# A change to a kernel

A Trainium2 kernel in raw Bass. Each change is traced through the code before it is run; then its result is given, and at the end why.

## The inputs

The reference program's inputs, by name, type and shape:

~~~text
x: float32 [2, 256, 64, 64]
L0_conv_gn_weight: float32 [256]
L0_conv_gn_bias: float32 [256]
L0_conv_qkv_weight: float32 [768, 256]
L0_conv_qkv_bias: float32 [768]
L0_conv_proj_weight: float32 [256, 256]
L0_conv_proj_bias: float32 [256]
L1_conv_gamma0: float32 [256]
L1_conv_beta0: float32 [256]
L1_conv_w0: float32 [256, 256, 3, 3]
L1_conv_gamma1: float32 [256]
L1_conv_beta1: float32 [256]
L1_conv_w1: float32 [256, 256, 3, 3]
~~~

## The kernel

This version passes the check below. Parts that the changes do not touch are left out, as marked.

~~~python
from contextlib import ExitStack
import numpy as np
import concourse.bass as bass
from concourse import mybir
ALU = mybir.AluOpType
ACT = mybir.ActivationFunctionType
F32 = mybir.dt.float32
F16 = mybir.dt.float16
AX = mybir.AxisListType
RMAX = bass.bass_isa.ReduceOp.max
P = 128
B, C, H, W = 2, 256, 64, 64
CB = C // P
HEADS = 4
HD = C // HEADS
GROUPS = 32
N = H * W
TB = 512
NB = N // TB
KT = N // P
QT = TB // P
UNITS = QT * NB
PBUF = 7
TAPS = 9
PW = W + 2
CR = 2 * TB // W
CT = CR * W
BLOCKS = H // CR
EPS = 1e-5
GN_EPS = BN_EPS = EPS
SHIFT = 32768.0
RANGE = 4096.0
GN_MAX = float(np.sqrt(C // GROUPS * N))
BN_MAX = float(np.sqrt(B * N))
GW, GB, QKVB, PB, BN0, BN1 = 0, 2, 4, 10, 12, 16
NPAR = 20
IDENT, GAVG, MASK = 0, P, 2 * P
NCONST = 2 * P + QT
BLOCKS_A = 2 * B * NB
XS = 4
HS = 3
XRANGE = 64.0
PER_BATCH = 2 * (NB - XS) + NB
LEAD = 3
LAG = 4
SUMS_AT = LAG
OUTPUT_AT = LAG - 1
NEGATE_AT = KT - 1 - LEAD
HALF_AT = KT - 4
ROWS_AT = KT - 2
def units_of(qb, kt):
    at = (qb + 1) * UNITS + kt + LEAD
    return [(at // UNITS, at % UNITS)] if at < NB * UNITS else []
def values_after(first, kt):
    if first:
        return [0] if kt == LAG - 1 else [kt - LAG] if kt > LAG else []
    if kt == LAG:
        return []
    return [kt - LAG] if kt < LAG else [kt - LAG - 1] if kt < KT - 1 else [kt - LAG - 1, kt - LAG]
def first_units(kb):
    return [(0, t * NB + kb) for t in range(QT)]
AHEAD = [(1, u) for u in range(LEAD)]
FIRST_UNITS = [unit for kb in range(NB) for unit in first_units(kb)]
STAGE_UNITS = FIRST_UNITS + AHEAD
VISITS = ([(2, 2, 1, 2, 2)] + [(0, 0, 1, 2, 2)] * 3 + [(0, 0, 0, 2, 2)] * 2 +
          [(0, 0, 0, 0, 2), (0, 0, 0, 0, 1)])
STAGE_ROWS = 2
def visit_units(step, visit):
    start = sum(map(sum, VISITS[:step])) + sum(VISITS[step][:visit])
    return STAGE_UNITS[start:start + VISITS[step][visit]]
def raw_load(b, hp, n):
    return b * PER_BATCH + hp * (NB - XS) + n - XS
def residual_load(b, n):
    return b * PER_BATCH + 2 * (NB - XS) + n
def unit_places():
    order = list(STAGE_UNITS)
    for qb in range(NB):
        for kt in range(KT):
            order += units_of(qb, kt)
    return {unit: i for i, unit in enumerate(order)}
PLACE = unit_places()
PAIR_UNITS = NB * UNITS
assert len(PLACE) == PAIR_UNITS
DVE_HALVES = list(range(13, 27))
LAST_HALVES = list(range(2, KT))
NP = 8
DIVIDE_AT = {LAG + 1 + part: part for part in range(NP)}
PS = TB // NP
SPLIT_AT = 16
LAST_BANKS = (5, 1, 2, 0)
def score_bank(it, kt, h):
    if it % NB == NB - 1:
        return LAST_BANKS[(2 * kt + h) % 4]
    return (2 * (it % NB * KT + kt) + h) % 3
def banks_free(it, kt):
    def user(i):
        return score_bank(it // NB * NB + i // (2 * KT), i // 2 % KT, i % 2)
    i = 2 * (it % NB * KT + kt)
    wanted = (user(i), user(i + 1))
    before = [j + 1 for j in range(max(i - 8, 0), i) if user(j) in wanted]
    return 2 * KT * (it // NB * NB) + max(before) if before else 0
def halves(it):
    return LAST_HALVES if it % NB == NB - 1 else DVE_HALVES
def sums_left(it):
    return it % (2 * NB) != 0
def halves_until(it, kt):
    return sum(len(halves(i)) for i in range(it)) + sum(t <= kt for t in halves(it))
class Shared:
    pass
def build(nc, x, qkv_t, proj_t, w0_t, w1_t, par_d, const_d, out):
    x1_d = nc.dram_tensor("x1_scratch", (B, CB, P, N), F32, kind="Internal").ap()
    with ExitStack() as top:
        def sem(name):
            return top.enter_context(nc.semaphore(name))
        def sb(stack, name, shape, dt=F32):
            return stack.enter_context(nc.sbuf_tensor(name, shape, dt))
        ps = top.enter_context(nc.psum_tensor("ps", [P, 8, TB], F32))
        ps_s = ps[:, 0:4, :].rearrange("p (s h) n -> p s h n", s=2)
        ps_max = ps[:, 4:6, :]
        ps_o = ps[:, 6, :]
        ps_misc = ps[:, 7, :]
        par = sb(top, "par", [P, NPAR])
        const = sb(top, "const", [P, NCONST])
        signs0 = sb(top, "signs0", [P, CB, TAPS, C], F16)
        wf = sb(top, "wf", [P, TAPS * C])
        wsum = sb(top, "wsum", [P, 2, CB])
        wmid = sb(top, "wmid", [P, CB, 2, 3, C], F16)
        wscale = sb(top, "wscale", [P, 3, CB])
        y_tile = sb(top, "y_tile", [P, 2, CB, TB])
# ... lines 130 to 141 left out
        x_in = [sem("x_in0"), sem("x_in1")]
        y_out = [sem("y_out0"), sem("y_out1")]
        pv_done = sem("pv_done")
        w_staged = sem("w_staged")
        wf_in, sign_done, wsum_ready = sem("wf_in"), sem("sign_done"), sem("wsum_ready")
        wmid_step = sem("wmid_step")
        g = Shared()
        g.ps, g.ps_s, g.ps_max, g.ps_o, g.ps_misc, g.par, g.const = ps, ps_s, ps_max, ps_o, ps_misc, par, const
        g.signs0, g.wf, g.wsum, g.y_tile, g.wmid, g.wmid_step = signs0, wf, wsum, y_tile, wmid, wmid_step
        g.y_out, g.w_staged, g.wf_in, g.sign_done, g.wsum_ready = y_out, w_staged, wf_in, sign_done, wsum_ready
        g.proj_w, g.ones, g.gn_a, g.gn_b, g.bound, g.fscale = proj_w, ones, gn_a, gn_b, bound, fscale
        g.exp_scale, g.qk_bias, g.proj_bias, g.bn_st, g.xt = exp_scale, qk_bias, proj_bias, bn_st, xt
        g.wscale = wscale
        g.x_used, g.x_in, g.pv_done = x_used, x_in, pv_done
        with ExitStack() as first:
            g.own = [slice(0, HD), slice(HD, P)]
            g.shift = sb(first, "shift", [P, P], F16)
            g.m_rows = sb(first, "m_rows", [P, 2, TB], F16)
            g.wst = sb(first, "wst", [P, CB, 3, P])
            g.y32 = sb(first, "y32", [P, 2, 2, TB])
            g.xn = sb(first, "xn", [P, XS, CB, TB])
            g.xn_in = [sem(f"xn_in{s}") for s in range(XS)]
            prologue(nc, x, qkv_t, proj_t, w0_t, par_d, const_d, g)
            attention(nc, x, qkv_t, w0_t, x1_d, g)
        convolutions(nc, x1_d, w1_t, out, g)
def middle_weights(nc, pool, g, signs, wmid, l, c):
    pool.wait_ge(g.sign_done, l * CB + c + 1)
    g0, g1, g2 = (signs[:, c, 3 * i:3 * (i + 1), :] for i in range(3))
    plus, minus = wmid[:, c, 0], wmid[:, c, 1]
    base = (l * CB + c) * 3
    nc.gpsimd.tensor_tensor(minus, g0, g2, ALU.add).then_inc(g.wmid_step, 1)
    pool.wait_ge(g.wmid_step, base + 1)
    nc.gpsimd.tensor_tensor(plus, minus, g1, ALU.add).then_inc(g.wmid_step, 1)
    pool.wait_ge(g.wmid_step, base + 2)
    nc.gpsimd.tensor_tensor(minus, minus, g1, ALU.subtract).then_inc(g.wmid_step, 1)
def sign_weights(nc, act, g, signs, layer, c):
    act.wait_ge(g.wf_in, 16 * (c + (layer * CB + 1)))
    nc.scalar.activation(signs[:, bass.ds(c, 1)].rearrange("p c t o -> p (c t o)"), g.wf[:],
                         ACT.Sign).then_inc(g.sign_done, 1)
    act.wait_ge(g.sign_done, c + (layer * CB + 1))
    nc.scalar.activation(g.wf[:], g.wf[:], ACT.Abs,
                         accum_out=g.wsum[:, layer, bass.ds(c, 1)]).then_inc(g.wsum_ready, 1)
def prologue(nc, x, qkv_t, proj_t, w0_t, par_d, const_d, g):
    par, const, ones = g.par, g.const, g.ones
    with ExitStack() as ctx:
        def sem(name):
            return ctx.enter_context(nc.semaphore(name))
        def sb(name, shape, dt=F32):
            return ctx.enter_context(nc.sbuf_tensor(name, shape, dt))
# ... lines 191 to 213 left out
        loc_ready, bound_ready = sem("loc_ready"), sem("bound_ready")
        pool_set = sem("pool_set")
        small_mm, gmean_mm, gdev_mm = sem("small_mm"), sem("gmean_mm"), sem("gdev_mm")
        block = ctx.enter_context(nc.Block())
        @block.sync
        def _(sp):
            for i in range(B * CB):
                sp.dma_start(xf[:, i, :], x[i // CB, i % CB]).then_inc(xf_in[i], 16)
            for s in range(XS):
                sp.dma_start(g.xn[:, s], x[0, :, :, s * TB:(s + 1) * TB].rearrange("c p n -> p c n")).then_inc(
                    g.xn_in[s], 16)
                if s == 1:
                    sp.dma_start(g.wst[:].rearrange("p c j o -> p (c j o)"), qkv_t[0]).then_inc(g.w_staged, 16)
            sp.dma_start(g.wf[:], w0_t[0]).then_inc(g.wf_in, 16)
        @block.scalar
        def _(act):
            act.dma_start(par[:], par_d).then_inc(par_in, 16)
            act.dma_start(wq[:].rearrange("p h c j o -> p h (c j o)"),
                          qkv_t.rearrange("h p n -> p h n")).then_inc(wq_in, 16)
            act.dma_start(g.proj_w[:], proj_t.rearrange("c p o -> p c o")).then_inc(proj_in, 16)
            act.dma_start(const[:], const_d).then_inc(const_in, 16)
            act.wait_ge(wq_in, 16)
            nc.scalar.activation(wq_abs[:], wq[:], ACT.Abs).then_inc(wq_abs_ready, 1)
            act.wait_ge(var_ready, 1)
            nc.scalar.activation(std[:], var[:], ACT.Sqrt).then_inc(std_ready, 1)
            act.wait_ge(std_ready, 1)
            nc.scalar.activation(spare[:], std[:], ACT.Exp, scale=-1.0)
        @block.gpsimd
        def _(pool):
            nc.gpsimd.memset(ones[:], 1.0).then_inc(pool_set, 1)
            pool.wait_ge(pool_set, 1)
            nc.gpsimd.memset(g.m_rows[:], 0.0).then_inc(pool_set, 1)
            nc.gpsimd.memset(g.shift[:], 0.0).then_inc(pool_set, 1)
            pool.wait_ge(pool_set, 3)
            for h in range(2):
                s0 = g.own[h].start
                nc.gpsimd.memset(g.shift[s0:s0 + QT, :], SHIFT).then_inc(pool_set, 1)
            pool.wait_ge(pool_set, 5)
            pool.wait_ge(loc_ready, 1)
            nc.gpsimd.partition_all_reduce(g.bound[:], loc[:], P, RMAX).then_inc(bound_ready, 1)
        @block.tensor
        def _(pe):
            mm = nc.tensor.matmul
            pe.wait_ge(wq_abs_ready, 1)
            pe.wait_ge(xnb_ready, 1)
            for j in range(2):
                for hp in range(2):
                    for c in range(CB):
                        mm(g.ps_misc[:, 2 * j + hp:2 * j + hp + 1], wq_abs[:, hp, c, j, :], xnb[:, c:c + 1],
                           start=(c == 0), stop=(c == CB - 1))
            pe.wait_ge(proj_in, 16)
            for m in range(CB):
                for c in range(CB):
                    last = mm(g.ps_misc[:, 4 + m:5 + m], g.proj_w[:, c, m * P:(m + 1) * P],
                              par[:, QKVB + 4 + c:QKVB + 5 + c], start=(c == 0), stop=(c == CB - 1))
            last.then_inc(small_mm, 1)
            pe.wait_ge(const_in, 16)
            pe.wait_ge(mv_ready, 1)
            mm(g.ps[:, 1, 0:2 * B * CB], const[:, GAVG:GAVG + P], mv[:].rearrange("p a b -> p (a b)"),
               start=True, stop=True).then_inc(gmean_mm, 1)
            pe.wait_ge(dev_ready, 1)
            mm(g.ps[:, 2, 0:B * CB], const[:, GAVG:GAVG + P], dev[:], start=True, stop=True).then_inc(gdev_mm, 1)
            pe.sem_inc(g.pv_done, 1)
        @block.vector
        def _(dve):
            steps = [0]
            def step(ins):
                steps[0] += 1
                ins.then_inc(small, 1)
                dve.wait_ge(small, steps[0])
            v = nc.vector
            dve.wait_ge(par_in, 16)
            step(v.scalar_tensor_tensor(out=apar[:], in0=par[:], scalar=-1.0, in1=par[:], op0=ALU.mult, op1=ALU.max))
            step(v.scalar_tensor_tensor(out=xnb[:], in0=apar[:, GW:GW + 2], scalar=GN_MAX, in1=apar[:, GB:GB + 2],
                                        op0=ALU.mult, op1=ALU.add))
            step(v.tensor_scalar(xnb[:], xnb[:], 1e-20, None, ALU.max))
            step(v.reciprocal(rx[:], xnb[:]))
            v.tensor_scalar(rx[:], rx[:], XRANGE, None, ALU.mult).then_inc(xnb_ready, 1)
            dve.wait_ge(xnb_ready, 1)
            bn = apar[:, BN0:BN0 + 8].rearrange("p (l k c) -> p l k c", l=2, k=2)
            step(v.scalar_tensor_tensor(out=cbound[:], in0=bn[:, :, 0, :], scalar=BN_MAX, in1=bn[:, :, 1, :],
                                        op0=ALU.mult, op1=ALU.add))
            def stats(i):
                dve.wait_ge(xf_in[i], 16)
                for n in range(NB):
                    last = v.bn_stats(gn_st[:, i, n, :], xf[:, i, n * TB:(n + 1) * TB])
                step(last)
                return v.bn_aggr(mv[:, i, :], gn_st[:, i].rearrange("p n s -> p (n s)"))
# ... lines 302 to 304 left out
            dve.wait_ge(small_mm, 1)
            step(v.tensor_tensor(qkb[:], g.ps_misc[:, 0:4], apar[:, QKVB:QKVB + 4], ALU.add))
            step(v.tensor_tensor(g.proj_bias[:], g.ps_misc[:, 4:6], par[:, PB:PB + 2], ALU.add))
            step(v.tensor_reduce(loc[:, 0:2], qkb[:].rearrange("p (j h) -> p j h", j=2), AX.X, ALU.max))
            v.tensor_reduce(loc[:, 2:4], cbound[:], AX.X, ALU.max).then_inc(loc_ready, 1)
            dve.wait_ge(gmean_mm, 1)
            step(v.tensor_copy(mvg[:].rearrange("p a b -> p (a b)"), g.ps[:, 1, 0:2 * B * CB]))
            step(v.tensor_tensor(tmp[:], mv[:, :, 0], mvg[:, :, 0], ALU.subtract))
            v.tensor_tensor(dev[:], tmp[:], tmp[:], ALU.mult).then_inc(dev_ready, 1)
            dve.wait_ge(bound_ready, 1)
            step(v.tensor_scalar(g.bound[:], g.bound[:], 1e-6, None, ALU.max))
            step(v.reciprocal(rb[:], g.bound[:]))
            step(v.tensor_scalar(g.fscale[:], rb[:], RANGE, None, ALU.mult))
            step(v.tensor_scalar(g.exp_scale[:], g.bound[:, 0:1], g.bound[:, 1:2], 1.0 / (RANGE * RANGE * HD ** 0.5),
                                 ALU.mult, ALU.mult))
            step(v.tensor_scalar(g.qk_bias[:, 0:2], par[:, QKVB:QKVB + 2], g.fscale[:, 0:1], None, ALU.mult))
            step(v.tensor_scalar(g.qk_bias[:, 2:4], par[:, QKVB + 2:QKVB + 4], g.fscale[:, 1:2], None, ALU.mult))
            for j in range(2):
                step(v.tensor_scalar(g.wscale[:, j], xnb[:], g.fscale[:, j:j + 1], 1.0 / XRANGE, ALU.mult, ALU.mult))
            step(v.tensor_scalar(g.wscale[:, 2], xnb[:], 1.0 / XRANGE, None, ALU.mult))
            dve.wait_ge(gdev_mm, 1)
            v.scalar_tensor_tensor(out=var[:], in0=g.ps[:, 2, 0:B * CB], scalar=GN_EPS, in1=mvg[:, :, 1],
                                   op0=ALU.add, op1=ALU.add).then_inc(var_ready, 1)
            dve.wait_ge(std_ready, 1)
            step(v.reciprocal(var[:], std[:]))
            for b in range(B):
                s = slice(b * CB, (b + 1) * CB)
                step(v.tensor_tensor(g.gn_a[:, s], var[:, s], par[:, GW:GW + 2], ALU.mult))
                step(v.tensor_tensor(tmp[:, s], mvg[:, s, 0], g.gn_a[:, s], ALU.mult))
                step(v.tensor_tensor(g.gn_b[:, s], par[:, GB:GB + 2], tmp[:, s], ALU.subtract))
                step(v.tensor_tensor(g.gn_a[:, s], g.gn_a[:, s], rx[:], ALU.mult))
                step(v.tensor_tensor(g.gn_b[:, s], g.gn_b[:, s], rx[:], ALU.mult))
            dve.sem_inc(g.x_used, 2)
def attention(nc, x, qkv_t, w0_t, x1_d, g):
    xt, y32, wst, x1t = g.xt, g.y32, g.wst, g.y_tile
    own, xn, shift, m_rows = g.own, g.xn, g.shift, g.m_rows
    ident = g.const[:, IDENT:IDENT + P]
    mask = g.const[:, MASK:MASK + QT].unsqueeze(2).to_broadcast([P, QT, P])
    with ExitStack() as ctx:
        def sem(name):
            return ctx.enter_context(nc.semaphore(name))
        def sb(name, shape, dt=F32):
            return ctx.enter_context(nc.sbuf_tensor(name, shape, dt))
        w_hi, w_lo = (sb(n, [P, CB, 2, P], F16) for n in ("w_hi", "w_lo"))
        x_hi, x_lo = (sb(n, [P, HS, CB, TB], F16) for n in ("x_hi", "x_lo"))
        k_hi, k_lo, q_hi, q_lo = (sb(n, [P, N], F16) for n in ("k_hi", "k_lo", "q_hi", "q_lo"))
        vals = sb("vals", [P, KT, P])
        prob = sb("prob", [P, PBUF, 2 * TB])
        acc_pool = sb("acc_pool", [P, 2, 2 * TB])
        half_sum = g.y_tile[:, 1, CB - 1]
        o_raw = sb("o_raw", [P, TB])
        o_all = sb("o_all", [P, CB, N])
        m_part = sb("m_part", [P, 2, 2, UNITS])
        m_max = sb("m_max", [P, 2 * QT])
        m_neg = sb("m_neg", [P, 2 * QT], F16)
        ident16 = sb("ident16", [P, P], F16)
        max_pair = [g.ps_max, g.ps[:, 6:8, :]]
        o_upper = g.ps[:, 3, :]
        def acc_dve(it):
            return g.ps[:, 4, :] if it % NB == NB - 1 else g.ps_misc
        xn_ready = [sem(f"xn_ready{c}") for c in range(CB)]
        w_scaled, w_hi_ready, w_lo_ready = sem("w_scaled"), sem("w_hi_ready"), sem("w_lo_ready")
        x_hi_ready, x_lo_ready = sem("x_hi_ready"), sem("x_lo_ready")
        q_done, k_done, v_done = sem("q_done"), sem("k_done"), sem("v_done")
        yq_ready, yk_ready = sem("yq_ready"), sem("yk_ready")
        q_hi_ready, k_hi_ready = sem("q_hi_ready"), sem("k_hi_ready")
        qlo_done, klo_done = sem("qlo_done"), sem("klo_done")
        v_copied = sem("v_copied")
        s_ready = sem("s_ready")
        exp_done = sem("exp_done")
        dve_add, pool_add = sem("dve_add"), sem("pool_add")
        tot_ready = sem("tot_ready")
        sum_ready = sem("sum_ready")
        o_copied = sem("o_copied")
        o_summed = sem("o_summed")
        half_copied = sem("half_copied")
        rec_ready = sem("rec_ready")
        norm_done = sem("norm_done")
        mx_ready, mx_used = sem("mx_ready"), sem("mx_used")
        m_max_done = sem("m_max_done")
        m_neg_ready = sem("m_neg_ready")
        ident_ready = sem("ident_ready")
        m_rows_ready = sem("m_rows_ready")
        m_rows_done = sem("m_rows_done")
        out_ready = sem("out_ready")
        x1_ready = sem("x1_ready")
        x1_used = sem("x1_used")
        block = ctx.enter_context(nc.Block())
        def cols(i, n=TB):
            return bass.ds(i * n, n)
        @block.sync
        def _(sp):
            def load(b, n, i):
                sp.wait_ge(g.x_used, i + 1)
                sp.dma_start(xt[:, n % 2], x[b, :, :, n * TB:(n + 1) * TB].rearrange("c p n -> p c n")).then_inc(
                    g.x_in[n % 2], 16)
            def store(b, n):
                sp.wait_ge(x1_ready, (b * NB + n + 3) * CB)
                sp.dma_start(x1_d[b, :, :, n * TB:(n + 1) * TB].rearrange("c p n -> p c n"), x1t[:, n % 2]).then_inc(
                    g.y_out[n % 2], 16)
            for b in range(B):
                for hp in range(2):
# ... lines 407 to 409 left out
                    if pair < B * 2 - 1:
# ... lines 411 to 413 left out
                        for s in range(XS):
                            sp.dma_start(xn[:, s], x[(pair + 1) // 2, :, :, s * TB:(s + 1) * TB].rearrange(
                                "c p n -> p c n")).then_inc(g.xn_in[s], 16)
                for n in range(NB):
# ... lines 418 to 420 left out
                for n in range(NB - 2, NB):
                    store(b, n)
        @block.gpsimd
        def _(pool):
            def split_q(it0, kb):
                if kb == 0:
                    pool.wait_ge(g.pv_done, 1 + it0 * KT)
                pool.wait_ge(q_hi_ready, it0 + kb + 1)
                pool.wait_ge(yq_ready, it0 + kb + 1)
                nc.gpsimd.tensor_tensor(q_lo[:, cols(kb)], y32[:, kb % 2, 0], q_hi[:, cols(kb)],
                                        ALU.subtract).then_inc(qlo_done, 1)
            def split_k(it0, kb):
                if kb == 0:
                    pool.wait_ge(g.pv_done, 1 + it0 * KT)
                pool.wait_ge(k_hi_ready, it0 + kb + 1)
                pool.wait_ge(yk_ready, it0 + kb + 1)
                nc.gpsimd.tensor_tensor(k_lo[:, cols(kb)], y32[:, kb % 2, 1], k_hi[:, cols(kb)],
                                        ALU.subtract).then_inc(klo_done, 1)
            def normalize_input(b, hp, n):
                it0, i = (b * 2 + hp) * NB, raw_load(b, hp, n)
                pool.wait_ge(g.x_in[n % 2], 16 * (i // 2 + 1))
                pool.wait_ge(v_done, it0 + n - XS + 1)
                c = CB - 1
                nc.gpsimd.tensor_scalar(xn[:, n % XS, c], xt[:, n % 2, c], g.gn_a[:, b * CB + c:b * CB + c + 1],
                                        g.gn_b[:, b * CB + c:b * CB + c + 1],
                                        ALU.mult, ALU.add).then_inc(xn_ready[c], 1)
                for c in range(CB):
                    pool.wait_ge(xn_ready[c], it0 + n + 1)
                pool.wait_ge(g.x_used, i + 2)
                pool.sem_inc(g.x_used, 1)
            def split_x(it0, n):
                pool.wait_ge(x_hi_ready, (it0 + n + 1) * CB)
                pool.wait_ge(x_lo_ready, (it0 + n) * CB)
                nc.gpsimd.tensor_tensor(x_lo[:, n % HS], xn[:, n % XS], x_hi[:, n % HS],
                                        ALU.subtract).then_inc(x_lo_ready, CB)
            def sums(it):
                acc = acc_pool[:, it % 2]
                for kt in range(KT):
# ... lines 459 to 463 left out
                    if kt == 1:
                        if it >= 2:
                            pool.wait_ge(sum_ready, it - 1)
                        nc.gpsimd.tensor_tensor(acc, prob[:, (n - 1) % PBUF], tile, ALU.add).then_inc(pool_add, 2)
                        continue
                    pool.wait_ge(pool_add, n)
                    part = slice(TB, 2 * TB) if kt in halves(it) else slice(0, 2 * TB)
                    nc.gpsimd.tensor_tensor(acc[:, part], acc[:, part], tile[:, part], ALU.add).then_inc(pool_add, 1)
                pool.wait_ge(pool_add, (it + 1) * KT)
                pool.wait_ge(half_copied, it + 1)
                nc.gpsimd.tensor_tensor(acc[:, 0:TB], acc[:, 0:TB], half_sum, ALU.add).then_inc(tot_ready, 1)
            pool.sem_inc(qlo_done, 2)
            pool.sem_inc(klo_done, 2)
# ... lines 477 to 498 left out
        def _(act):
            def evacuate_q(hp, it0, kb):
                act.wait_ge(q_done, it0 + kb + 1)
                nc.scalar.activation(q_hi[:, cols(kb)], g.ps[:, 1], ACT.Identity, bias=g.qk_bias[:, hp:hp + 1]).then_inc(q_hi_ready, 1)
                act.wait_ge(qlo_done, 1 + it0 + kb)
                nc.scalar.activation(y32[:, kb % 2, 0], g.ps[:, 1], ACT.Identity, bias=g.qk_bias[:, hp:hp + 1]).then_inc(yq_ready, 1)
            def evacuate_k(hp, it0, kb):
                act.wait_ge(k_done, it0 + kb + 1)
                nc.scalar.activation(k_hi[:, cols(kb)], g.ps[:, 0], ACT.Identity, bias=g.qk_bias[:, 2 + hp:3 + hp]).then_inc(k_hi_ready, 1)
                act.wait_ge(klo_done, 1 + it0 + kb)
                nc.scalar.activation(y32[:, kb % 2, 1], g.ps[:, 0], ACT.Identity, bias=g.qk_bias[:, 2 + hp:3 + hp]).then_inc(yk_ready, 1)
            def copy_v(it0, kb):
                act.wait_ge(v_done, it0 + kb + 1)
                nc.scalar.activation(vals[:, kb * QT:(kb + 1) * QT, :],
                                     g.ps[:, 2 + kb % 2].rearrange("p (t d) -> p t d", t=QT),
                                     ACT.Copy).then_inc(v_copied, 1)
            def softmax(it, first, last, weights_after, input_after):
                for kt in range(KT):
                    n = it * KT + kt
# ... lines 518 to 545 left out
            def copy_half(it):
                act.wait_ge(dve_add, halves_until(it, KT - 1))
                if it:
                    act.wait_ge(tot_ready, it)
                act.wait_ge(g.y_out[1], 16 + 16 * (it // (2 * NB)) * (NB // 2))
                nc.scalar.activation(half_sum, acc_dve(it), ACT.Copy).then_inc(half_copied, 1)
            def copy_output(it):
                act.wait_ge(g.pv_done, 1 + (it + 1) * KT)
                act.wait_ge(norm_done, (it + 1) * NP)
                nc.scalar.activation(o_raw[:], g.ps_o, ACT.Copy).then_inc(o_copied, 1)
            def scale_weights(pair, c, j):
                act.wait_ge(g.w_staged, 16 * (pair + 1))
                nc.scalar.activation(wst[:, c, j], wst[:, c, j], ACT.Copy,
                                     scale=g.wscale[:, j, c:c + 1]).then_inc(w_scaled, 1)
            def split_weights(pair):
                act.wait_ge(w_scaled, 3 * CB * (pair + 1))
                nc.scalar.activation(w_hi[:], wst[:, :, 0:2, :], ACT.Copy).then_inc(w_hi_ready, 1)
            def normalize(pair, n, c):
                i = pair // 2 * CB + c
                scale, bias = g.gn_a[:, i:i + 1], g.gn_b[:, i:i + 1]
                if n < XS:
                    act.wait_ge(g.xn_in[n], 16 * (pair + 1))
                    source = xn[:, n, c]
                else:
                    act.wait_ge(g.x_in[n % 2], 16 * (raw_load(pair // 2, pair % 2, n) // 2 + 1))
                    act.wait_ge(v_done, pair * NB + n - XS + 1)
                    source = xt[:, n % 2, c]
                nc.scalar.activation(xn[:, n % XS, c], source, ACT.Identity, bias=bias,
                                     scale=scale).then_inc(xn_ready[c], 1)
            def split_x(pair, n):
                it0 = pair * NB
                for c in range(CB):
                    act.wait_ge(xn_ready[c], it0 + n + 1)
                if it0 + n >= HS:
                    act.wait_ge(q_done, it0 + n - HS + 1)
                nc.scalar.activation(x_hi[:, n % HS], xn[:, n % XS], ACT.Copy).then_inc(x_hi_ready, CB)
            def split_part(pair, n, c):
                act.wait_ge(xn_ready[c], pair * NB + n + 1)
                nc.scalar.activation(x_hi[:, n % HS, c], xn[:, n % XS, c], ACT.Copy).then_inc(x_hi_ready, 1)
            act.sem_inc(o_copied, 1)
            nc.scalar.activation(ident16[:], ident, ACT.Copy).then_inc(ident_ready, 1)
            for n in range(HS):
                for c in range(CB):
# ... lines 589 to 594 left out
            for b in range(B):
                for hp in range(2):
# ... lines 597 to 612 left out
                    for qb in range(NB):
                        more = pair + 1 < 2 * B
                        softmax(it0 + qb, qb == 0, qb == NB - 1, pair + 1 if more and qb == NB - 3 else 0,
                                pair + 1 if more and qb == NB - 2 else 0)
                if b == 0:
                    for c in range(CB):
# ... lines 619 to 623 left out
        def _(pe):
            mm = nc.tensor.matmul
            def project_k(b, hp, kb):
                it0 = (b * 2 + hp) * NB
                pe.wait_ge(x_lo_ready, (it0 + kb + 1) * CB)
                if kb == 0:
                    pe.wait_ge(w_lo_ready, b * 2 + hp + 1)
                    pe.wait_ge(x1_ready, (b * NB + 1) * CB)
                if it0 + kb:
                    pe.wait_ge(yk_ready, it0 + kb)
                product(g.ps[:, 0], 1, kb).then_inc(k_done, 1)
            def project_q(it0, kb):
                if it0 + kb:
                    pe.wait_ge(yq_ready, it0 + kb)
                product(g.ps[:, 1], 0, kb).then_inc(q_done, 1)
            def product(into, j, kb):
                for c in range(CB):
                    for w, x_part in ((w_hi, x_hi), (w_hi, x_lo), (w_lo, x_hi)):
                        last = mm(into, w[:, c, j, :], x_part[:, kb % HS, c, :], start=(c == 0 and x_part is x_hi and w is w_hi),
                                  stop=(c == CB - 1 and w is w_lo))
                return last
            def project_v(b, it0, kb):
                pe.wait_ge(v_copied, 1 + it0 + kb)
                if kb == 1 and it0:
                    pe.wait_ge(o_summed, it0)
                if kb == 0:
                    pe.wait_ge(x1_ready, (b * NB + 2) * CB)
                for t in range(QT):
                    for c in range(CB):
                        last = mm(g.ps[:, 2 + kb % 2, t * P:(t + 1) * P], xn[:, kb % XS, c, t * P:(t + 1) * P],
                                  wst[:, c, 2, :], start=(c == 0), stop=(c == CB - 1))
                last.then_inc(v_done, 1)
            def first_maxima(it0, units):
                for unit in units:
                    i = PLACE[unit]
                    if i == 0 and it0:
                        pe.wait_ge(half_copied, it0)
                    if i == 1:
                        pe.wait_ge(o_copied, it0 + 1)
                        pe.wait_ge(norm_done, it0 * NP + (0 if it0 // NB % 2 else NP))
                    pe.wait_ge(q_hi_ready, it0 + unit[0] + 1)
                    pe.wait_ge(k_hi_ready, it0 + unit[1] % NB + 1)
                    pe.wait_ge(mx_used, it0 * UNITS + max(i, 1))
                    maximum(it0, unit, max_pair[i % 2])
            def maximum(it0, unit, into):
                block, u = unit
                t, kb = u // NB, u % NB
                for h in range(2):
                    last = mm(into[:, h], q_hi[own[h], block * TB + t * P:block * TB + (t + 1) * P],
                              k_hi[own[h], kb * TB:(kb + 1) * TB], start=True, stop=True)
                last.then_inc(mx_ready, 1)
            def maxima_of(it0, units):
                for unit in units:
                    block, u = unit
                    t, kb = u // NB, u % NB
                    pe.wait_ge(mx_used, 1 + it0 * UNITS + PLACE[unit])
                    for h in range(2):
                        for side in own:
                            first = block * TB + t * P + side.start
                            last = mm(g.ps_max[side, h], q_hi[own[h], first:first + HD],
                                      k_hi[own[h], kb * TB:(kb + 1) * TB], start=True, stop=True)
                    last.then_inc(mx_ready, 1)
            def max_rows(it, into):
                pe.wait_ge(ident_ready, 1)
                pe.wait_ge(m_neg_ready, it + 1)
                for h in range(2):
                    last = mm(into[h * HD:h * HD + QT, 0:P], m_neg[:, h * QT:(h + 1) * QT], ident16[:],
                              start=True, stop=True)
                last.then_inc(m_rows_ready, 1)
            def column_sums(it):
                pe.wait_ge(tot_ready, it + 1)
                for h in range(2):
                    last = mm(g.ps_misc[own[h], :], g.ones[:, 0:HD], acc_pool[:, it % 2, h * TB:(h + 1) * TB],
                              start=True, stop=True)
                last.then_inc(sum_ready, 1)
            def values(n):
                pe.wait_ge(exp_done, 2 * (n + 1))
                kt = n % KT
                for keys, into in ((own[0], g.ps_o), (own[1], o_upper)):
                    for h in range(2):
                        last = mm(into[own[h], :], vals[keys, kt, own[h]], prob[keys, n % PBUF, h * TB:(h + 1) * TB],
                                  start=(kt == 0), stop=(kt == KT - 1))
                last.then_inc(g.pv_done, 1)
            def scores(it, qb, kt):
                if banks_free(it, kt):
                    pe.wait_ge(exp_done, banks_free(it, kt))
                for k, q in ((k_hi, q_hi), (k_lo, q_hi), (k_hi, q_lo)):
                    for h in range(2):
                        for side in own:
                            first = kt * P + side.start
                            mm(g.ps[side, score_bank(it, kt, h)], k[own[h], first:first + HD], q[own[h], cols(qb)],
                               start=(k is k_hi and q is q_hi), stop=False)
                if kt == 0:
                    pe.wait_ge(m_rows_done, it + 1)
                for h in range(2):
                    for side in own:
                        last = mm(g.ps[side, score_bank(it, kt, h)], shift[own[h], side], m_rows[own[h], qb % 2],
                                  start=False, stop=True)
                last.then_inc(s_ready, 1)
            def query_block(it, qb):
                first, last = qb == 0, qb == NB - 1
                it0 = it - qb
                for kt in range(KT):
                    scores(it, qb, kt)
                    maxima_of(it0, units_of(qb, kt))
                    if kt == ROWS_AT and not last:
                        pe.wait_ge(half_copied, it + 1)
                        max_rows(it + 1, g.ps_misc)
                    if kt == SUMS_AT and sums_left(it):
                        column_sums(it - 1)
                    for old in values_after(first, kt):
                        if old == 0 and first:
                            pe.wait_ge(mx_used, 1 + it0 * UNITS + len(STAGE_UNITS))
                        elif old == 0:
                            pe.wait_ge(o_copied, it + 1)
                            pe.wait_ge(o_summed, it)
                        values(it * KT + old)
                if last:
                    for old in range(KT - LAG, KT):
                        values(it * KT + old)
            def output_projection(b, n2, s, later):
                pe.wait_ge(norm_done, b * (2 * NB * NP) + (2 * NB - later + 1) * NP)
                pe.wait_ge(x1_ready, (b * NB + n2 * 2 + s + 1) * CB)
                if s:
                    pe.wait_ge(o_summed, (b + 1) * 2 * NB)
                for m in range(CB):
                    for c in range(CB):
                        last = mm(g.ps_s[:, s, m], g.proj_w[:, c, m * P:(m + 1) * P],
                                  o_all[:, c, cols(n2 * 2 + s)], start=(c == 0), stop=(c == CB - 1))
                last.then_inc(out_ready, 1)
            for b in range(0, B):
                for hp in range(0, 2):
                    pair = b * 2 + hp
                    it0 = pair * NB
                    for step in range(NB):
                        if step == 0:
# ... lines 760 to 770 left out
                        if step == NB - 1:
                            pe.wait_ge(v_copied, 2 + it0 + step)
                            max_rows(it0, g.ps[:, STAGE_ROWS])
                        project_v(b, it0, step)
                        first_maxima(it0, visit_units(step, 4))
# ... lines 776 to 788 left out
        def _(dve):
# ... lines 790 to 797 left out
            def maximum(it0, unit, source):
                block, u = unit
                dve.wait_ge(mx_ready, it0 * UNITS + PLACE[unit] + 1)
                v.tensor_reduce(m_part[:, block % 2, :, u], source, AX.X, ALU.max).then_inc(mx_used, 1)
            def maxima_of(it0, units):
                for unit in units:
                    maximum(it0, unit, g.ps_max)
            def scale_weights(pair):
                dve.wait_ge(g.w_staged, 16 * (pair + 1))
                for c in range(CB):
                    for j in range(3):
                        v.tensor_scalar(wst[:, c, j], wst[:, c, j], g.wscale[:, j, c:c + 1], None,
                                        ALU.mult).then_inc(w_scaled, 1)
            def split_weights(pair):
                dve.wait_ge(w_hi_ready, pair + 1)
                v.tensor_tensor(w_lo[:], wst[:, :, 0:2, :], w_hi[:], ALU.subtract).then_inc(w_lo_ready, 1)
            def split_x(pair, n):
                for c in range(CB):
                    split_part(pair, n, c)
            def split_part(pair, n, c):
                dve.wait_ge(x_hi_ready, (pair * NB + n) * CB + c + 1)
                dve.wait_ge(x_lo_ready, (pair * NB + n) * CB + c)
                v.tensor_tensor(x_lo[:, n % HS, c], xn[:, n % XS, c], x_hi[:, n % HS, c],
                                ALU.subtract).then_inc(x_lo_ready, 1)
            def first_maxima(it0, units):
                for unit in units:
                    maximum(it0, unit, max_pair[PLACE[unit] % 2])
            def negate_max(it):
                block = it % NB
                done = max(PLACE[block, u] for u in range(UNITS)) + 1
                dve.wait_ge(mx_used, 1 + (it - block) * UNITS + done)
                v.tensor_reduce(m_max[:], m_part[:, block % 2].rearrange("p h (t k) -> p (h t) k", k=NB), AX.X,
                                ALU.max).then_inc(m_max_done, 1)
                dve.wait_ge(m_max_done, it + 1)
                v.tensor_scalar(m_neg[:], m_max[:], -1.0 / SHIFT, None, ALU.mult).then_inc(m_neg_ready, 1)
            def write_max_rows(it, slot, source):
                dve.wait_ge(m_rows_ready, it + 1)
                v.tensor_tensor(m_rows[:, slot].rearrange("p (a n) -> p a n", a=QT),
                                source[:, 0:P].unsqueeze(1).to_broadcast([P, QT, P]),
                                mask, ALU.mult).then_inc(m_rows_done, 1)
            def invert(it, part):
                if part == 0:
                    dve.wait_ge(sum_ready, it + 1)
                c = slice(part * PS, (part + 1) * PS)
                v.reciprocal(g.ps_misc[:, c], g.ps_misc[:, c]).then_inc(rec_ready, 1)
            def normalize(it, part):
                if part == 0:
                    dve.wait_ge(o_copied, it + 2)
                    dve.wait_ge(o_summed, it + 1)
                hp, qb = it // NB % 2, it % NB
                c = slice(part * PS, (part + 1) * PS)
                dve.wait_ge(rec_ready, it * NP + (part + 1))
                v.tensor_tensor(o_all[:, hp, qb * TB + part * PS:qb * TB + (part + 1) * PS], o_raw[:, c],
                                g.ps_misc[:, c], ALU.mult).then_inc(norm_done, 1)
            def divide(it, part):
                if part:
                    normalize(it, part - 1)
                invert(it, part)
                if part == NP - 1:
                    normalize(it, part)
            def add_half(it, kt):
                if kt not in halves(it):
                    return
                done = halves_until(it, kt)
                dve.wait_ge(exp_done, 2 * (it * KT + kt) + 1)
                tile, acc = prob[:, (it * KT + kt) % PBUF, 0:TB], acc_dve(it)
                if kt == halves(it)[0]:
                    if sums_left(it) and it % NB != NB - 1:
                        dve.wait_ge(norm_done, (it + 1) * NP)
                    v.tensor_copy(acc, tile).then_inc(dve_add, 1)
                else:
                    dve.wait_ge(dve_add, done - 1)
                    v.tensor_tensor(acc, acc, tile, ALU.add).then_inc(dve_add, 1)
            def add_upper(it):
                dve.wait_ge(o_copied, it + 2)
                v.tensor_tensor(o_raw[:], o_raw[:], o_upper, ALU.add).then_inc(o_summed, 1)
            def query_block(it, qb):
                first, last = qb == 0, qb == NB - 1
                it0 = it - qb
                for kt in range(KT):
                    if kt == LAG and not first:
                        add_upper(it - 1)
                    maxima_of(it0, units_of(qb, kt))
                    if kt == NEGATE_AT and not last:
                        negate_max(it + 1)
                    if kt == ROWS_AT and not last:
                        write_max_rows(it + 1, (qb + 1) % 2, g.ps_misc)
                    if kt in DIVIDE_AT and sums_left(it):
                        divide(it - 1, DIVIDE_AT[kt])
                    if kt:
                        add_half(it, kt - 1)
                    if last and it + 1 < 2 * B * NB and kt % 2 == 0:
                        i = (kt - SPLIT_AT) // 2
                        if i == 0:
# ... lines 892 to 911 left out
            def statistics(b, n2, s):
                nn = b * NB + n2 * 2 + s
                for m in range(CB):
                    v.bn_stats(g.bn_st[:, m, nn, :],
                               x1t[:, s, m]).then_inc(x1_used, 1)
# ... lines 917 to 937 left out
def convolutions(nc, x1_d, w1_t, out, g):
    with ExitStack() as ctx:
        def sem(name):
            return ctx.enter_context(nc.semaphore(name))
        def sb(name, shape, dt=F32):
            return ctx.enter_context(nc.sbuf_tensor(name, shape, dt))
        rows = sb("rows", [P, 2, CB, CR + 2, W])
        comb = sb("comb", [P, CB, 4, CR // 2, W])
        parts = sb("parts", [P, 2, CB, 2, 4, CR // 2, PW], F16)
        hid = sb("hid", [P, CB, B, N])
        signs1 = sb("signs1", [P, CB, TAPS, C], F16)
        wmid = (g.wmid, sb("wmid1", [P, CB, 2, 3, C], F16))
        half1 = sb("half1", [P, CB, TB])
# ... lines 951 to 980 left out
        def where(k):
            b, q = k // BLOCKS % B, k % BLOCKS
            return b, q, max(q * CR - 1, 0), min((q + 1) * CR + 1, H)
        def slot_rows(k):
            b, q, first, end = where(k)
            return slice(first - (q * CR - 1), end - (q * CR - 1))
        @block.sync
        def _(sp):
            def load_rows(k):
                b, q, first, end = where(k)
                if k >= 2:
                    sp.wait_ge(comb_done, (k - 1) * CB * 4)
                for c in range(CB):
                    sp.dma_start(rows[:, k % 2, c, slot_rows(k), :].rearrange("p r w -> p (r w)"),
                                 x1_d[b, c, :, first * W:end * W]).then_inc(rows_in[k % 2][c], 16)
            def load_weights(c):
                sp.wait_ge(g.wsum_ready, CB + c)
                sp.dma_start(g.wf[:], w1_t[c]).then_inc(g.wf_in, 16)
            def load_residual(k):
                b, q, _, _ = where(k)
                sp.dma_start(res[k % 2], x1_d[b, :, :, q * CT:(q + 1) * CT].rearrange("c p n -> p c n")).then_inc(
                    res_in[k % 2], 16)
# ... lines 1003 to 1022 left out
        def _(pool):
            edges = parts[:].rearrange("p s c h k r w -> p (s c h k r) w")
            nc.gpsimd.memset(edges[:, :, 0:1], 0.0).then_inc(border, 1)
            nc.gpsimd.memset(edges[:, :, PW - 1:PW], 0.0).then_inc(border, 1)
            for c in range(CB):
                middle_weights(nc, pool, g, signs1, wmid[1], 1, c)
# ... lines 1029 to 1037 left out
            def relu(l, k, blocks=range(CB)):
                b, q, first, end = where(k)
                dst = rows[:, k % 2, :, slot_rows(k), :]
                for c in blocks:
                    if l == 0:
                        act.wait_ge(rows_in[k % 2][c], 16 * (k // 2 + 1))
                    else:
                        act.wait_ge(comb_done, (k - 1) * CB * 4)
                    src = dst[:, c] if l == 0 else hid[:, c, b, first * W:end * W].rearrange("p (r w) -> p r w", w=W)
                    nc.scalar.activation(dst[:, c], src, ACT.Relu, bias=bn_b[:, l, c:c + 1],
                                         scale=bn_a[:, l, c:c + 1]).then_inc(relu_done, 1)
            def split_hi(k, blocks=range(CB)):
                if k >= 2:
                    act.wait_ge(conv_ready, (k - 1) * CB)
                for c in blocks:
                    for pos in range(4):
                        act.wait_ge(comb_done, (k * CB + c) * 4 + pos + 1)
                        nc.scalar.activation(parts[:, k % 2, c, 0, pos, :, 1:W + 1], comb[:, c, pos],
                                             ACT.Copy).then_inc(hi_done, 1)
            def half(l, k):
                for m in range(CB):
                    act.wait_ge(conv_ready, k * CB + m + 1)
                    act.wait_ge(mid_done, k * CB + m + 1)
                    nc.scalar.activation(half1[:, m], g.ps[:, 4 * m + 1, :], ACT.Copy,
                                         scale=cs[:, l, 1:2]).then_inc(half_done, 1)
# ... lines 1063 to 1083 left out
            def weights(l, c, pos, dx):
                if pos in (1, 2):
                    return wmid[l][:, c, pos - 1, dx]
                return signs[l][:, c, (0 if pos == 0 else 6) + dx]
# ... lines 1088 to 1118 left out
        def _(dve):
            v = nc.vector
            steps = [0]
            def step(ins):
                steps[0] += 1
                ins.then_inc(small, 1)
                dve.wait_ge(small, steps[0])
            def batch_norm(l):
                par, col = g.par, (BN0, BN1)[l]
                for m in range(CB):
                    step(v.bn_aggr(bmv[:, m, :], g.bn_st[:, m].rearrange("p n s -> p (n s)")))
                v.tensor_scalar(bvar[:], bmv[:, :, 1], BN_EPS, None, ALU.add).then_inc(bvar_ready, 1)
                dve.wait_ge(bstd_ready, l + 1)
                step(v.reciprocal(brs[:], bstd[:]))
                step(v.tensor_tensor(btmp[:], brs[:], par[:, col:col + 2], ALU.mult))
                step(v.tensor_scalar(bn_a[:, l, :], btmp[:], g.fscale[:, 2 + l:3 + l], None, ALU.mult))
                step(v.tensor_tensor(brs[:], bmv[:, :, 0], btmp[:], ALU.mult))
                step(v.tensor_tensor(btmp[:], par[:, col + 2:col + 4], brs[:], ALU.subtract))
                v.tensor_scalar(bn_b[:, l, :], btmp[:], g.fscale[:, 2 + l:3 + l], None, ALU.mult).then_inc(bn_ready, 1)
            def layer_scale(l):
                dve.wait_ge(wsum_mm, l + 1)
                step(v.tensor_scalar(wmean[:], g.ps[:, 7, 0:1], 1.0 / (C * C * TAPS * RANGE), None, ALU.mult))
                step(v.tensor_tensor(cs[:, l, 0:1], wmean[:], g.bound[:, 2 + l:3 + l], ALU.mult))
                for i, f in ((1, 0.5), (2, -0.5), (3, -1.0)):
                    last = v.tensor_scalar(cs[:, l, i:i + 1], cs[:, l, 0:1], f, None, ALU.mult)
                last.then_inc(scale_ready, 1)
                dve.wait_ge(scale_ready, l + 1)
            def lo_part(k, c, pos):
                dve.wait_ge(hi_done, (k * CB + c) * 4 + pos + 1)
                hi, lo = (parts[:, k % 2, c, h, pos, :, 1:W + 1] for h in range(2))
                v.tensor_tensor(lo, comb[:, c, pos], hi, ALU.subtract).then_inc(lo_done, 1)
            def combine(k):
# ... lines 1151 to 1154 left out
                if edge is not None:
                    if k >= 2:
                        dve.wait_ge(comb_done, (k - 1) * CB * 4)
                    v.memset(slot[:, :, edge, :], 0.0).then_inc(zero_rows, 1)
                    dve.wait_ge(zero_rows, 2 * (k // BLOCKS) + (1 if q == 0 else 2))
                for c in range(CB):
                    dve.wait_ge(relu_done, k * CB + c + 1)
# ... lines 1162 to 1208 left out
def constants():
    c = np.zeros((P, NCONST), np.float32)
    c[:, IDENT:IDENT + P] = np.eye(P)
    size = C // GROUPS
    c[:, GAVG:GAVG + P] = np.kron(np.eye(P // size), np.ones((size, size))) / size
    for t in range(QT):
        c[[t, HD + t], MASK + t] = 1.0
    return c
def columns(*vectors):
    return np.ascontiguousarray(np.concatenate([np.asarray(v).reshape(-1, P) for v in vectors]).T)
def kernel(**inputs):
# ... lines 1220 to 1234 left out
    args = [nc.dram_tensor(f"in_{k}", v.shape, F32, kind="ExternalInput").ap() for k, v in arrays.items()]
    args.append(nc.dram_tensor("out_y", (B, CB, P, N), F32, kind="ExternalOutput").ap())
# ... lines 1237 to 1240 left out
~~~

## The check

Each version is built for the chip and then run in the instruction-level simulator with its race detector on. The run must end, and the outputs must be finite and agree with the reference within bounds. A version can fail by a data race, a semaphore race, a deadlock, NaN or inf, wrong values, a read of memory that it has not written, or a refusal by the build. The simulator fills memory that was never written with NaN and refuses most reads of bytes that still belong to an earlier tile. The race detector takes semaphore waits and drains, with what follows from them, as order. Queue order serves between TensorE's matmuls and transposes, except in the row-tile case below; on another engine it does not order a compute instruction's write after an earlier compute instruction's read, whatever the distance. It also counts as data races, when nothing orders them, two engines on one PSUM bank and 32-partition quadrant, reads included; two matmuls from different row tiles of one tiling mode into one bank and quadrant; and two Pool instructions in which different Q7 cores both read or both write the same 16 partitions, the cores being counted from each operand's start partition. A wait on an engine's compute instruction covers its earlier compute instructions. Most reads of SBUF or PSUM bytes last written under another tensor's name are refused, padding included.

## Change 1, to the kernel above

~~~diff
--- before.py
+++ after.py
@@ -157,6 +157,7 @@
             g.own = [slice(0, HD), slice(HD, P)]
             g.shift = sb(first, "shift", [P, P], F16)
             g.m_rows = sb(first, "m_rows", [P, 2, TB], F16)
+            g.m_neg = sb(first, "m_neg", [P, 2, HD], F16)
             g.wst = sb(first, "wst", [P, CB, 3, P])
             g.y32 = sb(first, "y32", [P, 2, 2, TB])
             g.xn = sb(first, "xn", [P, XS, CB, TB])
@@ -244,11 +245,12 @@
             pool.wait_ge(pool_set, 1)
             nc.gpsimd.memset(g.m_rows[:], 0.0).then_inc(pool_set, 1)
             nc.gpsimd.memset(g.shift[:], 0.0).then_inc(pool_set, 1)
-            pool.wait_ge(pool_set, 3)
+            nc.gpsimd.memset(g.m_neg[:], 0.0).then_inc(pool_set, 1)
+            pool.wait_ge(pool_set, 4)
             for h in range(2):
                 s0 = g.own[h].start
                 nc.gpsimd.memset(g.shift[s0:s0 + QT, :], SHIFT).then_inc(pool_set, 1)
-            pool.wait_ge(pool_set, 5)
+            pool.wait_ge(pool_set, 6)
             pool.wait_ge(loc_ready, 1)
             nc.gpsimd.partition_all_reduce(g.bound[:], loc[:], P, RMAX).then_inc(bound_ready, 1)
         @block.tensor
@@ -337,7 +339,7 @@
             dve.sem_inc(g.x_used, 2)
 def attention(nc, x, qkv_t, w0_t, x1_d, g):
     xt, y32, wst, x1t = g.xt, g.y32, g.wst, g.y_tile
-    own, xn, shift, m_rows = g.own, g.xn, g.shift, g.m_rows
+    own, xn, shift, m_rows, m_neg = g.own, g.xn, g.shift, g.m_rows, g.m_neg
     ident = g.const[:, IDENT:IDENT + P]
     mask = g.const[:, MASK:MASK + QT].unsqueeze(2).to_broadcast([P, QT, P])
     with ExitStack() as ctx:
@@ -356,7 +358,6 @@
         o_all = sb("o_all", [P, CB, N])
         m_part = sb("m_part", [P, 2, 2, UNITS])
         m_max = sb("m_max", [P, 2 * QT])
-        m_neg = sb("m_neg", [P, 2 * QT], F16)
         ident16 = sb("ident16", [P, P], F16)
         max_pair = [g.ps_max, g.ps[:, 6:8, :]]
         o_upper = g.ps[:, 3, :]
@@ -687,8 +688,8 @@
                 pe.wait_ge(ident_ready, 1)
                 pe.wait_ge(m_neg_ready, it + 1)
                 for h in range(2):
-                    last = mm(into[h * HD:h * HD + QT, 0:P], m_neg[:, h * QT:(h + 1) * QT], ident16[:],
-                              start=True, stop=True)
+                    for side in own:
+                        last = mm(into[own[h], side], m_neg[side, h], ident16[side, side], start=True, stop=True)
                 last.then_inc(m_rows_ready, 1)
             def column_sums(it):
                 pe.wait_ge(tot_ready, it + 1)
@@ -829,7 +830,8 @@
                 v.tensor_reduce(m_max[:], m_part[:, block % 2].rearrange("p h (t k) -> p (h t) k", k=NB), AX.X,
                                 ALU.max).then_inc(m_max_done, 1)
                 dve.wait_ge(m_max_done, it + 1)
-                v.tensor_scalar(m_neg[:], m_max[:], -1.0 / SHIFT, None, ALU.mult).then_inc(m_neg_ready, 1)
+                v.tensor_scalar(m_neg[:, :, 0:QT], m_max[:].rearrange("p (h t) -> p h t", h=2), -1.0 / SHIFT, None,
+                                ALU.mult).then_inc(m_neg_ready, 1)
             def write_max_rows(it, slot, source):
                 dve.wait_ge(m_rows_ready, it + 1)
                 v.tensor_tensor(m_rows[:, slot].rearrange("p (a n) -> p a n", a=QT),
~~~

### Trace

1. The diff, hunk by hunk.
 - `g.m_neg` becomes `[P, 2, HD]` F16 in the `first` stack, 256 bytes per partition.
 - Pool adds a memset of it to 0.0. The `pool_set` waits move from 3 to 4 and from 5 to 6.
 - `attention` takes `m_neg` from `g`, and its own `[P, 2 * QT]` tensor of 16 bytes goes.
 - `max_rows` on TensorE goes from two matmuls to four. Each has a 64-partition contraction, 64 stationary columns and 64 moving columns. They go into `ps_misc` (bank 7), or into `g.ps[:, STAGE_ROWS]` (bank 2).
 - `negate_max` on VectorE writes `m_neg[:, :, 0:QT]` from `m_max` viewed as `p h t`.

2. Space and lifetime. The growth is 256 - 16 = 240 bytes before padding, which is small. The tensor lives in `first`, which encloses both `prologue` and `attention`, so its name holds from the memset to the last read.

3. Do the Pool counts still add up? `ones` gives 1, then `m_rows`, `shift` and `m_neg` give 2, 3 and 4. `wait_ge(pool_set, 4)` therefore needs all four completions before the two SHIFT memsets write over `shift`. Those give 5 and 6, and `wait_ge(pool_set, 6)` precedes the all-reduce. Each full memset starts at partition 0, so each core keeps its own 16 partitions. The SHIFT memsets at partitions 0 and 64 touch disjoint partitions, and both come after the wait for 4. The counts agree.

4. Is the memset of `m_neg` ordered before VectorE writes columns 0:4 of each half? Pool raises `bound_ready` after its wait for 6, and VectorE in the prologue runs `dve.wait_ge(bound_ready, 1)`. Every `negate_max` comes later on VectorE. TensorE reads `m_neg` after `pe.wait_ge(m_neg_ready, it + 1)`, which carries both the VectorE write and what preceded it. Columns 4:64 stay at zero from the memset, so no unwritten byte is read.

5. `negate_max` shapes. `m_max` has 2 * QT = 8 columns laid out as `(h t)`, and its view is `[128, 2, 4]`. The output `m_neg[:, :, 0:4]` is also `[128, 2, 4]`. It is an SBUF write of F16 from F32, a legal operand pair. Reuse for the next block: `write_max_rows(it, ...)` waits on `m_rows_ready` at it + 1, which TensorE raises after its reads of `m_neg`. The following `negate_max` comes later on VectorE. That write after read is ordered.

6. Arithmetic of `max_rows`. With h = 0 and side = 0:64, the stationary operand is `m_neg[0:64, 0]`, 64 by 64, and the moving one is `ident16[0:64, 0:64]`. The output `into[0:64, 0:64]` gets row m, column n equal to `m_neg[n, 0, m]`. With side = 64:128, `ident16[64:128, 64:128]` is again an identity block, and the output is `into[0:64, 64:128]`. Rows 0 to 3 hold the four negated maxima over 128 queries, and rows 4 to 63 are zero. For h = 1 the rows are 64 to 127. The mask picks rows t and HD + t, so the values come out as before. Both operands start at the same partition (0 or 64), and the output starts at 0 or 64, so placement is legal.

7. Does `start=True` on the second side damage the first? It clears has_written bits over bank and quadrants, not data. Each output is a single matmul with no later accumulation, so cleared bits cost nothing here.

8. Which row tiles do the four matmuls use, and where do they write? The row tile follows the partitions of the stationary and moving operands. The order on TensorE is:
 - h = 0, side 0:64: row tile 0, bank 7, partitions 0-63, quadrants 0 and 1.
 - h = 0, side 64:128: row tile 64, bank 7, partitions 0-63, quadrants 0 and 1.
 - h = 1, side 0:64: row tile 0, bank 7, partitions 64-127, quadrants 2 and 3.
 - h = 1, side 64:128: row tile 64, bank 7, partitions 64-127, quadrants 2 and 3.
 The first and second are both 64 by 64 tiles of one tiling mode, and they share bank 7 and quadrants 0 and 1. Their columns 0:64 and 64:128 are disjoint, but the PSUM page of the Trainium skill says different row tiles may not access one bank at once, and that software must order them. It reports error 1004 at four or more columns per matmul; each here has 64.

9. Is there anything between them? The loop holds only the `mm` calls, and the single `last.then_inc(m_rows_ready, 1)` comes after the fourth. The waits on `ident_ready` and `m_neg_ready` stand before the first. The check takes queue order between TensorE instructions except across row tiles, so queue order does not serve here.

10. Does another printed routine do this safely? In `scores` the row tile is `own[h]` and the bank is `score_bank(it, kt, h)`. For it = 0, kt = 0 that gives bank 0 for h = 0 and bank 1 for h = 1. In `maxima_of` the row tile is `own[h]` and the bank is 4 + h. In `values` the keys at `own[0]` go to bank 6 and those at `own[1]` to bank 3. Each row tile has a bank of its own there. The former `max_rows` contracted over all 128 partitions and had no row tiles. The new loop varies the row tile through `side` while the bank stays fixed.

11. Is the conflict met on every run? The first `max_rows(it0, g.ps[:, STAGE_ROWS])` runs at step 7 of the first pair, under `if step == NB - 1`. It puts all four into bank 2 with the same pairing. The calls in `query_block` hit bank 7 at kt = 30 of each block but the last of a pair. No condition skips it.

12. Other users of the banks. Quadrants 1 and 3 are newly written by `max_rows`. In bank 7, `pe.wait_ge(half_copied, it + 1)` covers ScalarE's read of `acc_dve`. The `divide` reads end by kt = 12, before `negate_max` at kt = 28 raises `m_neg_ready`. In bank 2, `pe.wait_ge(v_copied, 2 + it0 + step)` stands before the call; the initial increment of `v_copied` lies in left-out lines. Nothing further stands out in the printed lines.

13. Weighing. Values, counts, initialisation and lifetime of `m_neg` all hold. The one fault is the pair of matmuls from row tiles 0 and 64 into one bank and the same quadrants with no semaphore between them. It occurs on every schedule, first in bank 2 at the end of the first stage. The forecast is a data race reported there.

Verdict before the run: it fails with a data race (chance of passing: 4 in 100).

### Result

The version failed with a data race.

~~~text
PsumBankConflict: PSUM bank conflict (core 0): PE WRITE(ps) and the earlier PE WRITE(ps) both use PSUM bank 2, partitions 0-31, and nothing orders them: the earlier instruction is PE instruction #235 and engine PE is only synchronized with PE instructions through #230. PSUM collision: two Tensor Engine matmuls from different row tiles (stationary operands at SBUF partitions 0 and 64, tiling mode 64x64) write the same PSUM bank quadrant (partitions 0-63 and 0-63) without ordering. The PE array runs different row tiles of one tiling mode concurrently; on trn2 this is NRT error 1004 (PSUM_COLLISION) at 4 or more fp32 columns per matmul and silently wrong sums at 1-2 columns.
Prior Instruction I-10665 :  PE Matmult wait:S[m_neg_ready]>=1 out=[dt.float32@ps_set+1024:[[4096, 64], [1, 64]]] in=[dt.float16@ident16_set:[[128, 64], [1, 64]], dt.float16@m_neg_set:[[128, 64], [1, 64]]] start_tensor_calc=True stop_tensor_calc=True tile_size=(64, 64) tile_position=(0, 0) 
Current Instruction I-10666 :  PE Matmult out=[dt.float32@ps_set+1088:[[4096, 64], [1, 64]]] in=[dt.float16@ident16_set+8256:[[128, 64], [1, 64]], dt.float16@m_neg_set+8192:[[128, 64], [1, 64]]] start_tensor_calc=True stop_tensor_calc=True tile_size=(64, 64) tile_position=(64, 0) 
~~~

## Trying a fix

Steps 8 and 9 found this. The message's bank 2 is `STAGE_ROWS`; I-10665 and I-10666 are the h = 0 matmuls at tile positions (0, 0) and (64, 0). A repair needs a semaphore wait between row tiles; one bank keeps `write_max_rows` unchanged.

~~~diff
--- before.py
+++ after.py
@@ -387,4 +387,5 @@
         ident_ready = sem("ident_ready")
         m_rows_ready = sem("m_rows_ready")
+        m_rows_half = sem("m_rows_half")
         m_rows_done = sem("m_rows_done")
         out_ready = sem("out_ready")
@@ -688,7 +689,11 @@
                 pe.wait_ge(ident_ready, 1)
                 pe.wait_ge(m_neg_ready, it + 1)
-                for h in range(2):
-                    for side in own:
+                for side in own:
+                    if side is own[1]:
+                        pe.wait_ge(m_rows_half, it + 1)
+                    for h in range(2):
                         last = mm(into[own[h], side], m_neg[side, h], ident16[side, side], start=True, stop=True)
+                    if side is own[0]:
+                        last.then_inc(m_rows_half, 1)
                 last.then_inc(m_rows_ready, 1)
             def column_sums(it):
~~~

Both matmuls of row tile 0 now complete before either of row tile 64 starts, in bank 2 and in bank 7. `max_rows` runs once for each `it` in rising order, so `it + 1` matches the new count, and `m_rows_ready` keeps its count. Later scores in bank 2 follow `m_rows_done`. The risks are one more semaphore and a conflict hidden behind the first, perhaps in a left-out line; both look small. Chance of passing: 88 in 100.

The patched version passed the check.

The run confirms that `m_rows_half` separates the row tiles in banks 2 and 7, with no second fault; the patched version was not run on a chip. The patch cures the fault, because the wait orders the writes themselves. A wait was not the only possible repair, as the text before the patch has it: a separate bank for each row tile would keep them apart too, but `write_max_rows` would then have to read two banks. It gives up the overlap of the two row tiles inside `max_rows`, including between the `h = 0` and `h = 1` outputs, which share no quadrant. The padded `m_neg` and the 64 by 64 matmuls stay.

## Why change 1 failed

The deciding rule is on the PSUM page of the Trainium skill: different row tiles may not access one bank at the same time, and software has to order them. Before the change each `max_rows` matmul contracted over all 128 partitions, so there were no two row tiles to keep apart.

A chip would be harmed: the page measured error 1004 at four or more fp32 columns per matmul, and these have 64. This kernel itself was not run on a chip.

The trace in hindsight. The forecast before the change was run was right. Steps 8 and 9 decided it, and step 11 placed the first conflict in bank 2, as the message does.

Step 10 is false in "Each row tile has a bank of its own there": in `scores`, bank 0 serves `h = 0` at `kt = 0` and `h = 1` at `kt = 1`. The wait on `exp_done` at `banks_free(0, 1)` = 1 orders those two.

Recounted and sound: 240 bytes of growth, `pool_set` values 4 and 6, the divide ending at `kt` 12, `NEGATE_AT` 28, `ROWS_AT` 30.

Step 12 leaves the first increment of `v_copied` to unprinted lines. The patched version keeps the `m_neg` memset and layout, and the check accepts them.

To carry over. When a matmul is split along its contraction into row tiles, list row tile, PSUM bank and output quadrants for each piece. Two pieces from different row tiles of one tiling mode into one bank and quadrant must be ordered by a wait or an explicit drain, or by what follows from one, even where their columns are disjoint; otherwise give each row tile its own bank.
